# A change to a kernel

A Trainium2 kernel in raw Bass. Each change is traced through the code before it is run; then its result is given, and at the end why.

## The inputs

From the reference program:

~~~python
kernel_name = 'mk_sandwich_d2_jaxref_r8_48b1c0'
~~~

The reference program's inputs, by name, type and shape:

~~~text
L0_attn_x: float32 [2, 1024, 128]
L0_attn_mem: float32 [64, 128]
L0_attn_wq: float32 [128, 128]
L0_attn_wk: float32 [128, 128]
L0_attn_wv: float32 [128, 128]
L0_attn_wo: float32 [128, 128]
L0_attn_w1: float32 [512, 128]
L0_attn_b1: float32 [512]
L0_attn_w2: float32 [128, 512]
L0_attn_b2: float32 [128]
L0_attn_lin1: float32 [128, 128]
L0_attn_lin2: float32 [128, 128]
L0_attn_alpha: float32 []
L0_attn_theta: float32 []
L0_ffn_router_w: float32 [8, 128]
L0_ffn_Wg: float32 [8, 352, 128]
L0_ffn_Wu: float32 [8, 352, 128]
L0_ffn_Wd: float32 [8, 128, 352]
L1_attn_Wd_q_w: float32 [128, 64]
L1_attn_Wd_q_b: float32 [64]
L1_attn_Wu_q_w: float32 [64, 128]
L1_attn_Wu_q_b: float32 [128]
L1_attn_Wq_r_w: float32 [64, 128]
L1_attn_Wq_r_b: float32 [128]
L1_attn_Wk_r_w: float32 [128, 128]
L1_attn_Wk_r_b: float32 [128]
L1_attn_Wd_kv_w: float32 [128, 64]
L1_attn_Wd_kv_b: float32 [64]
L1_attn_Wu_k_w: float32 [64, 128]
L1_attn_Wu_k_b: float32 [128]
L1_attn_Wu_v_w: float32 [64, 128]
L1_attn_Wu_v_b: float32 [128]
L1_attn_Wo_w: float32 [128, 128]
L1_attn_Wo_b: float32 [128]
L1_ffn_W_r: float32 [128, 128]
L1_ffn_W_k: float32 [128, 128]
L1_ffn_W_v: float32 [128, 128]
L1_ffn_mu_r: float32 [128]
L1_ffn_mu_k: float32 [128]
~~~

## The kernel

This version passes the check below. Parts that the changes do not touch are left out, as marked.

~~~python
from contextlib import ExitStack
import numpy as np
import concourse.bass as bass
from concourse import mybir
F32 = mybir.dt.float32
BF16 = mybir.dt.bfloat16
U32 = mybir.dt.uint32
ALU = mybir.AluOpType
ACT = mybir.ActivationFunctionType
AX = mybir.AxisListType
P = 128
B, S, D = 2, 1024, 128
# ... lines 13 to 16 left out
TOK = B * S
# ... lines 18 to 21 left out
KW = P + WIN
PADC = P * (T0 + 1)
E, TOPK, I = 8, 2, 352
NH1, DH1 = 16, 8
DC = 64
NB = 512
# ... lines 28 to 45 left out
        self.sem, self.n = sem, 0
    def add(self, ins):
        self.n += 1
        ins.then_inc(self.sem, 1)
        return self.n
def build(nc, packA, packB, packC, x_in, mem, out):
# ... lines 52 to 55 left out
    with ctx:
        def sb(name, shape, dt=F32, c=ctx):
            return c.enter_context(nc.sbuf_tensor(name, shape, dt))
        def sem(name):
            return ctx.enter_context(nc.semaphore(name))
# ... lines 61 to 63 left out
        def w(name):
            for off, t in held:
                if name in off:
                    a, n = off[name]
                    return t[:, a:a + n]
# ... lines 69 to 74 left out
        ps = ctx.enter_context(nc.psum_tensor("ps", [P, 8, NB], F32))
# ... lines 76 to 84 left out
        XNT = sb("XNT", [P, TOK])
# ... lines 86 to 117 left out
def residual_norm(nc, sems, ident, ps, X, Y, mv, XNT, epsc, number, out=None):
    NJ = TT // 4
    with ExitStack() as c:
        def sb(name, shape, dt=F32):
            return c.enter_context(nc.sbuf_tensor("r%d_" % number + name, shape, dt))
# ... lines 123 to 205 left out
                        ins.then_inc(sems["turned"], 1)
# ... lines 207 to 214 left out
def first_layer(nc, sem, w, ident, idb, ps, X, Y, y_stat, epsc, WA, WB, packA, packB, x_in, mem,
                loaded_a, loaded_b, loaded_x):
    SCALE = 1.0 / float(np.sqrt(DH0).astype(np.float32))
    with ExitStack() as c0:
        def sb(name, shape, dt=F32):
            return c0.enter_context(nc.sbuf_tensor(name, shape, dt))
# ... lines 221 to 225 left out
        with ExitStack() as c:
            def sbi(name, shape, dt=F32):
                return c.enter_context(nc.sbuf_tensor(name, shape, dt))
# ... lines 229 to 241 left out
            mem_in, dve_done, var_ready, std_ready = (sem("mem_in"), sem("l0_dve_done"), sem("l0_var_ready"),
                                                      sem("l0_std_ready"))
            x_padded = sem("x_padded")
            xn_ready, turned, xt_ready = sem("l0_xn_ready"), sem("l0_turned"), sem("l0_xt_ready")
            qk_ready, q_out, k_out, v_ready, v_out = (sem("qk_ready"), sem("q_out"), sem("k_out"), sem("v_ready"),
# ... lines 247 to 250 left out
            with nc.Block() as block:
# ... lines 252 to 277 left out
                def _(dve):
                    chain = Count(dve_done)
# ... lines 280 to 298 left out
                    dve.wait_ge(dve_done, chain.add(dve.tensor_copy(b1h[:, 0, :], b1)))
                    chain.add(dve.tensor_copy(b1s[0:1, :], b1h[0:1, 0, :]))
                    dve.wait_ge(dve_done, chain.add(dve.tensor_tensor(b1t[:, 0, :], b1, b1h[:, 0, :], ALU.subtract)))
                    dve.wait_ge(dve_done, chain.add(dve.tensor_copy(b1h[:, 1, :], b1t[:, 0, :])))
                    chain.add(dve.tensor_copy(b1s[32:33, :], b1h[32:33, 1, :]))
                    dve.wait_ge(dve_done, chain.add(dve.tensor_tensor(b1t[:, 1, :], b1t[:, 0, :], b1h[:, 1, :], ALU.subtract)))
                    dve.wait_ge(dve_done, chain.add(dve.tensor_copy(b1s[64:65, :], b1t[64:65, 1, :])))
                    dve.wait_ge(dve_done, chain.add(dve.tensor_scalar(nwoT[:, :], w("woT"), -1.0, None, ALU.mult)))
                @block.scalar
                def _(act):
# ... lines 309 to 311 left out
                    act.activation(std[:, :, :], mv[:, :, 1:2], ACT.Sqrt, bias=epsc[:, :]).then_inc(std_ready, 1)
                    for j in range(5):
                        act.wait_ge(turned, j + 1)
                        n = NB if j < 4 else P
                        act.activation(XT[:, NPM + NB * j:NPM + NB * j + n], ps[:, j % 2, 0:n], ACT.Copy).then_inc(xt_ready, 1)
                    act.wait_ge(loaded_a, 16)
                    for j in range(5):
                        n = NB if j < 4 else PADC - 4 * NB
                        act.wait_ge(qk_ready, 2 * j + 1)
                        act.activation(QT[:, NB * j:NB * j + n], ps[:, 2 + j % 2, 0:n], ACT.Copy).then_inc(q_out, 1)
                        act.wait_ge(qk_ready, 2 * j + 2)
# ... lines 323 to 327 left out
                    for j in range(5):
                        act.wait_ge(v_ready, j + 1)
                        m = min(4, T0 + 1 - 4 * j)
                        act.activation(V[:, 4 * j:4 * j + m, :],
                                       ps[:, 6 + j % 2, 0:m * P].rearrange("p (t d) -> p t d", d=P),
                                       ACT.Copy).then_inc(v_out, 1)
                    act.wait_ge(v_out, 5)
                @block.tensor
                def _(pe):
                    pe.wait_ge(loaded_a, 16)
                    pe.wait_ge(mem_in, 32)
                    for t in range(T0):
# ... lines 340 to 343 left out
                        if t % 4 == 3 or t == T0 - 1:
                            ins.then_inc(turned, 1)
                    pe.wait_ge(x_padded, 2)
                    for j in range(5):
# ... lines 348 to 352 left out
                        pe.matmul(ps[:, 2 + j % 2, 0:n], w("wqT"), XT[:, NB * j:NB * j + n], start=True, stop=True).then_inc(qk_ready, 1)
                        pe.matmul(ps[:, 4 + j % 2, 0:n], w("wkT"), XT[:, NB * j:NB * j + n], start=True, stop=True).then_inc(qk_ready, 1)
# ... lines 355 to 375 left out
            SB = (0, 1)
            OB, ZB, HB, EB = 2, 3, 4, 5
            with nc.Block() as block:
                @block.tensor
                def _(pe):
                    pe.wait_ge(cast, 4)
                    for s in range(T0 + 2):
                        t, g, l = s, s - 1, s - 2
                        if t < T0:
# ... lines 385 to 388 left out
                            for k in range(2):
                                dst = ps[:, SB[k], 0:2 * KW]
# ... lines 391 to 393 left out
                            ins.then_inc(q["s_ready"], 1)
# ... lines 395 to 448 left out
                def _(act):
                    for s in range(T0 + 1):
# ... lines 451 to 456 left out
                        if t < T0:
# ... lines 458 to 461 left out
                            for h in range(NH0):
                                act.activation(Pm[:, h, :], ps[:, SB[h // 2], KW * (h % 2):KW * (h % 2 + 1)], ACT.Exp,
                                               bias=nbias[:, h:h + 1], scale=SCALE,
# ... lines 465 to 471 left out
                        if t < T0:
# ... lines 473 to 475 left out
                            act.activation(PTB[:, :, :], ps[0:WIN, SB[1], :].rearrange("p (k n) -> p k n", k=NH0),
                                           ACT.Copy).then_inc(q["ptb_out"], 1)
                        if 0 <= g < T0:
# ... lines 479 to 481 left out
                            act.activation(errT[:, :], ps[:, EB, P:2 * P], ACT.Copy).then_inc(q["errt_ready"], 1)
                        if t < T0:
# ... lines 484 to 486 left out
                            act.activation(Osb[:, :], ps[:, OB, 0:P], ACT.Copy).then_inc(q["osb_ready"], 1)
                @block.vector
                def _(dve):
                    dve.wait_ge(x_in_ready, 16)
                    for s in range(T0 + 1):
                        t, g = s, s - 1
                        if t < T0:
                            dve.wait_ge(q["s_ready"], t + 1)
# ... lines 495 to 501 left out
                            dve.tensor_scalar(nbias[:, :], nmax[:, t % 2, :], SCALE, None, ALU.mult).then_inc(q["nbias_ready"], 1)
                        if 0 <= g < T0:
# ... lines 504 to 507 left out
                            dve.scalar_tensor_tensor(out=H2[:, :], in0=Th[:, :], scalar=1.0, in1=ps[:, ZB, :],
                                                     op0=ALU.add, op1=ALU.mult).then_inc(q["h_ready"], 1)
                            dve.wait_ge(q["h_ready"], g + 1)
                            dve.scalar_tensor_tensor(out=U[:, :], in0=Th[:, :], scalar=1.0, in1=H2[:, :],
                                                     op0=ALU.subtract, op1=ALU.mult).then_inc(q["u_done"], 1)
# ... lines 513 to 521 left out
                        if 0 <= g < T0:
# ... lines 523 to 530 left out
                            dve.scalar_tensor_tensor(out=W2[:, :], in0=Th[:, :], scalar=2.0, in1=U[:, :],
                                                     op0=ALU.mult, op1=ALU.subtract).then_inc(q["w_done"], 1)
                        if t < T0:
                            dve.wait_ge(q["osb_ready"], t + 1)
                            dve.tensor_tensor(OT[:, P * t:P * (t + 1)], Osb[:, :], ps[:, OB, P:2 * P], ALU.mult).then_inc(q["ot_ready"], 1)
                        if 0 <= g < T0:
# ... lines 537 to 541 left out
                            dve.scalar_tensor_tensor(out=dz[:, :], in0=W2[:, :], scalar=2.0, in1=ps[:, ZB, :],
                                                     op0=ALU.add, op1=ALU.mult).then_inc(q["dz_ready"], 1)
# ... lines 544 to 553 left out
def updated_mlp(nc, sem, w, ident, ps, XT, OT, dzsum, errsum, G1, G2, Y, y_stat, loaded_b):
    with ExitStack() as c:
        def sb(name, shape, dt=F32):
            return c.enter_context(nc.sbuf_tensor("um_" + name, shape, dt))
# ... lines 558 to 566 left out
        dve_done, bsum_ready, g2t_ready, g2s_ready, new_ready = (sem("um_dve_done"), sem("um_bsum_ready"),
# ... lines 568 to 570 left out
        g_psum, tanh_ready, mg_ready, turned, y_ready = (sem("um_g_psum"), sem("um_tanh_ready"), sem("um_mg_ready"),
                                                         sem("um_turned"), sem("um_y_ready"))
        a_done = sem("um_a_done")
        NJ = TOK // NB
        cols = [SM * (j // 2) + NPM + NB * (j % 2) for j in range(NJ)]
        with nc.Block() as block:
            @block.vector
            def _(dve):
                chain = Count(dve_done)
# ... lines 580 to 583 left out
                dve.wait_ge(dve_done, chain.n)
# ... lines 585 to 588 left out
                dve.wait_ge(dve_done, chain.n)
                dve.scalar_tensor_tensor(out=w1n[:, :], in0=G1, scalar=nth[:, 2:3], in1=w1k[:, :],
                                         op0=ALU.mult, op1=ALU.add).then_inc(new_ready, 1)
                dve.wait_ge(bsum_ready, 1)
                dve.scalar_tensor_tensor(out=b1n[:, :], in0=ps[:, 0, 0:HC], scalar=nth[:, 2:3], in1=b1k[:, :],
                                         op0=ALU.mult, op1=ALU.add).then_inc(new_ready, 1)
                dve.scalar_tensor_tensor(out=b2n[:, :], in0=ps[:, 0, HC:HC + 1], scalar=nth[:, 0:1], in1=b2k[:, :],
                                         op0=ALU.mult, op1=ALU.add).then_inc(new_ready, 1)
                dve.wait_ge(g2t_ready, 1)
                dve.scalar_tensor_tensor(out=w2n[:, :], in0=ps[:, 1, :], scalar=nth[:, 1:2], in1=w2k[:, :],
                                         op0=ALU.mult, op1=ALU.add).then_inc(new_ready, 1)
                for j in range(NJ):
# ... lines 601 to 607 left out
                    dve.scalar_tensor_tensor(out=a1[:, :], in0=t1[:, :], scalar=1.0, in1=swaT[:, :],
                                             op0=ALU.add, op1=ALU.mult).then_inc(a_done, 1)
                    dve.wait_ge(tanh_ready, 2 * j + 2)
                    dve.wait_ge(mem_ready, j + 1)
                    dve.scalar_tensor_tensor(out=a2[:, :], in0=t2[:, :], scalar=1.0, in1=memT[:, :],
                                             op0=ALU.add, op1=ALU.mult).then_inc(a_done, 1)
                    dve.wait_ge(a_done, 2 * j + 2)
                    if j:
                        dve.wait_ge(turned, j)
# ... lines 617 to 624 left out
            def _(pe):
# ... lines 626 to 643 left out
                for j in range(NJ):
# ... lines 645 to 662 left out
                    ins.then_inc(turned, 1)
# ... lines 664 to 666 left out
            def _(act):
                act.wait_ge(new_ready, 4)
                for j in range(NJ):
                    for k in range(HC):
# ... lines 671 to 673 left out
                        act.activation(hT[:, k, :], ps[:, k, :], ACT.Silu, bias=b1n[:, k:k + 1]).then_inc(h_ready, 1)
# ... lines 675 to 678 left out
                    act.activation(memT[:, :], ps[:, 4, :], ACT.Identity, bias=b2n[:, :]).then_inc(mem_ready, 1)
# ... lines 680 to 683 left out
                    act.wait_ge(turned, j + 1)
# ... lines 685 to 687 left out
def wait(eng, sem, value):
    if isinstance(value, int) and value <= 0:
        return
    eng.wait_ge(sem, value)
def experts(nc, sem, w, ident, ps, XNT, Y, y_stat, loaded_b, WC, packC, loaded_c):
    with ExitStack() as c:
        def sb(name, shape, dt=F32):
            return c.enter_context(nc.sbuf_tensor("ex_" + name, shape, dt))
# ... lines 696 to 699 left out
        dve_done, logits_ready, d_ready, e_ready = sem("ex_dve_done"), sem("ex_logits_ready"), sem("ex_d_ready"), sem("ex_e_ready")
        with nc.Block() as block:
            @block.sync
            def _(sp):
                sp.dma_start(WC[:, :], packC).then_inc(loaded_c, 16)
            @block.tensor
            def _(pe):
                pe.wait_ge(loaded_b, 16)
                for t in range(TT):
                    ins = pe.matmul(ps[:, 0, E * t:E * (t + 1)], XNT[:, P * t:P * (t + 1)], w("routerT"), start=True, stop=True)
# ... lines 710 to 715 left out
            def _(dve):
                chain = Count(dve_done)
                def then(ins):
                    dve.wait_ge(dve_done, chain.add(ins))
                dve.wait_ge(logits_ready, 1)
                then(dve.tensor_copy(L[:, :, :], ps[:, 0, 0:TT * E].rearrange("p (t e) -> p t e", e=E)))
                for t in range(TT):
                    n = chain.add(dve.max(M8[:, t, :], L[:, t, :]))
                dve.wait_ge(dve_done, n)
                for t in range(TT):
                    n = chain.add(dve.max_index(I8[:, t, :], M8[:, t, :], L[:, t, :]))
                then(dve.tensor_tensor(dd[:, :, :], M8[:, :, 1:2], M8[:, :, 0:1], ALU.subtract))
                dve.nop().then_inc(d_ready, 1)
                dve.wait_ge(e_ready, 1)
                then(dve.tensor_scalar(dn[:, :, :], ee[:, :, :], 1.0, None, ALU.add))
                then(dve.reciprocal(w1[:, :, :], dn[:, :, :]))
                then(dve.tensor_tensor(w2[:, :, :], ee[:, :, :], w1[:, :, :], ALU.mult))
                then(dve.tensor_copy(IF[:, :, :], I8[:, :, 0:2]))
                no = w("expert_no").unsqueeze(1).to_broadcast([P, TT, E])
                for k, (cc, CC, ww) in enumerate(((c1, C1, w1), (c2, C2, w2))):
                    then(dve.tensor_tensor(cc[:, :, :], IF[:, :, k:k + 1].to_broadcast([P, TT, E]), no, ALU.is_equal))
                    then(dve.tensor_tensor(CC[:, :, :], cc[:, :, :], ww[:, :, :].to_broadcast([P, TT, E]), ALU.mult))
                then(dve.tensor_tensor(COMB[:, :, :], C1[:, :, :], C2[:, :, :], ALU.add))
        NJ, NC = TOK // NB, E * I // P
# ... lines 740 to 744 left out
        ct_psum, ct_out, comb_out, cb_ready, gu_ready, silu_ready, cw_ready, mixed, h_ready, down_done, yt_out, turned, y_out = (
            sem("ex_" + n) for n in ("ct_psum ct_out comb_out cb_ready gu_ready silu_ready cw_ready mixed h_ready down_done yt_out "
                                     "turned y_out").split())
# ... lines 748 to 762 left out
        with nc.Block() as block:
            @block.tensor
            def _(pe):
                pe.transpose(ps[:, TB, 0:P], COMB[:, :, :].rearrange("p t e -> p (t e)"), ident).then_inc(ct_psum, 1)
                def gate_up(i, ch):
                    n = NC * i + ch
                    x = XNT[:, bass.ds(NB * i, NB)]
# ... lines 770 to 773 left out
                def down(i, ch):
                    wait(pe, h_ready, NC * i + ch + 1)
                    if ch == 0:
                        wait(pe, yt_out, i)
                    pe.matmul(ps[:, YB, :], wd[:, D * ch:D * (ch + 1)], h[:, ch % 2, :], start=(ch == 0),
                              stop=(ch == NC - 1)).then_inc(down_done, 1)
                def turn(i):
# ... lines 781 to 786 left out
                    ins.then_inc(turned, 1)
                def body(i, first):
                    for ch in range(NC):
                        gate_up(i, ch)
                        if ch >= 2:
                            down(i, ch - 2)
                        elif not first:
                            down(i - 1, NC + ch - 2)
# ... lines 795 to 800 left out
                for ch in (NC - 2, NC - 1):
                    down(NJ - 1, ch)
                turn(NJ - 1)
            @block.scalar
            def _(act):
                act.wait_ge(ct_psum, 1)
                act.activation(combT[:, :], ps[:, TB, 0:P], ACT.Copy).then_inc(ct_out, 1)
                def sum_out(i):
                    wait(act, down_done, NC * (i + 1))
                    wait(act, turned, i)
                    act.activation(yT[:, :], ps[:, YB, :], ACT.Copy).then_inc(yt_out, 1)
                def y_of(i):
                    wait(act, turned, i + 1)
                    act.activation(Y[:, bass.ds(4 * i, 4), :], ps[:, TB, :].rearrange("p (t d) -> p t d", d=D),
                                   ACT.Copy).then_inc(y_out, 1)
# ... lines 816 to 831 left out
            def _(pool):
                def body(i):
                    for ch in range(NC):
# ... lines 835 to 839 left out
                        pool.tensor_tensor(cw[:, ch % 2, :], sg[:, ch % 2, :], CB[:, e, :], ALU.mult).then_inc(cw_ready, 1)
# ... lines 841 to 844 left out
            def _(dve):
                def body(i, first, last):
                    for ch in range(NC):
                        n = NC * i + ch
                        _, rest = owners(ch)
                        wait(dve, cw_ready, n + 1)
                        if rest:
                            e, a, b = rest
                            wait(dve, silu_ready, n + 1)
                            wait(dve, cb_ready, 16 * (E * i + e + 1))
                            dve.tensor_tensor(cw[a:b, ch % 2, :], sg[a:b, ch % 2, :], CB[a:b, e, :], ALU.mult).then_inc(mixed, 1)
# ... lines 856 to 858 left out
                        dve.tensor_tensor(h[:, ch % 2, :], cw[:, ch % 2, :], ps[:, UB + ch % 4, :], ALU.mult).then_inc(h_ready, 1)
# ... lines 860 to 865 left out
                body(0, True, False)
                with dve.Fori(1, NJ - 1) as i:
                    body(i, False, False)
                body(NJ - 1, False, True)
                dve.wait_ge(y_out, NJ)
                y_stat.block(dve, Y, NJ - 1)
                y_stat.wait_all(dve)
            @block.sync
            def _(sp):
                sp.wait_ge(ct_out, 1)
                for j in range(NJ):
                    sp.dma_start(comb[j, :, :, :].rearrange("e t p -> t e p"), combT[4 * E * j:4 * E * (j + 1), :]).then_inc(comb_out, 16)
                sp.wait_ge(comb_out, 16 * NJ)
                def body(i):
                    for e in range(E):
                        wait(sp, cb_ready, 16 * (E * i + e))
                        wait(sp, h_ready, NC * (i - 1) + last_chunk(e) + 1)
                        src = comb[bass.ds(i, 1), e, :, :].rearrange("o t p -> (o t p)")
                        sp.dma_start(CB[:, e, :], src.partition_broadcast(P)).then_inc(cb_ready, 16)
                for i in range(NJ):
                    body(i)
                sp.wait_ge(cb_ready, 16 * E * NJ)
def second_attention(nc, sem, w, ident, idb, ps, XNT, Y, y_stat, loaded_c):
    NG = B * NH1 // 4
    KC = S // P
    SCALE = 1.0 / float(np.sqrt(np.float32(NH1 + DC + DC)))
    NR, MR = 9 * DH1, 96
    KR = MR + 3
    NQ = 3
    with ExitStack() as c0:
        def sb(name, shape, dt=F32):
            return c0.enter_context(nc.sbuf_tensor("sa_" + name, shape, dt))
        VA = sb("VA", [P, NG, KC, 4, DH1 + 1])
        ATT = sb("ATT", [P, B, KC, 4, 4 * DH1])
        parts_q = nc.dram_tensor("parts_q", [NG, 3, 4 * DH1, S], BF16, kind="Internal").ap()
# ... lines 901 to 909 stand in the diff
                sp.wait_ge(st_ready, 2 * (IT * (g - NQ + 1) + 3))
            for i in range(3):
                for j in range(3):
                    r = DH1 * (3 * i + j)
                    for dst, parts, k in ((QS, parts_q, i), (KS, parts_k, j)):
                        src = parts[g, k, :, :] if isinstance(g, int) else parts[bass.ds(g, 1), k, :, :].rearrange("o f n -> (o f) n")
                        sp.dma_start(dst[r:r + DH1, bass.ds(g % NQ, 1), :, :].rearrange("d o h n -> d (o h) n"),
                                     src.rearrange("(h d) n -> d h n", d=DH1)).then_inc(stacked, 16)
# ... lines 918 to 993 stand in the diff
                            ins = dve.tensor_tensor(VA[:, 4 * b:4 * b + 4, kc + n, :, 0:DH1],
                                                    ps[:, 7, P * n:P * (n + 1)].rearrange("p (g h d) -> p g h d", h=4, d=DH1),
                                                    w("b_uv_row").rearrange("p (g h d) -> p g h d", h=4, d=DH1), ALU.add)
# ... lines 997 to 1002 stand in the diff
                    for j in range(NJ):
                        b, pos = j // 2, slice(NB * (j % 2), NB * (j % 2 + 1))
                        for k, parts in enumerate((parts_q, parts_k)):
# ... lines 1006 to 1027 stand in the diff
        def items(last):
            out = []
            for s in range(SLOTS):
                out.append(("scores", s // 4, s % 4))
                if s == 1:
                    out.append(("maxima", 0, 3))
                if s in (10, 18, 26) and not last:
                    out.append(("maxima", 1, s // 8 - 1))
            return out
        def item_count(g, k, half=1):
            return 2 * (IT * g + 3 + k) + half + 1
        def slot_count(g, s, half=1, last=False):
            return item_count(g, items(last).index(("scores", s // 4, s % 4)), half)
        def maxima_item(g, h):
            if h == 3:
                return item_count(g, 2)
            if isinstance(g, int) and g == 0:
                return 2 * (h + 1)
            return item_count(g - 1, items(False).index(("maxima", 1, h)))
        def sums_in_slot(s):
            if s == 0:
                return [(1, KC - 2, 3)]
            if s in (1, 2):
                return [(1, KC - 1, 2 * s - 2), (1, KC - 1, 2 * s - 1)]
            if s in (6, 7, 8):
                return [(0, 0, s - 6)]
            if s == 9:
                return [(0, 0, 3), (0, 1, 0)]
            return [(0, (s - 5) // 4, (s - 5) % 4)] if s > 9 else []
# ... lines 1057 to 1082 stand in the diff
                        wait(pe, stacked, 16 * NSTACK * (g + 1))
                    wait(pe, smax_done, SLOTS * g + x - 1)
                    for n in range(2):
                        ins = pe.matmul(ps[:, 2 * (x % 2) + n, :], QS[0:MR, bass.ds(par, 1), h, P * qt:P * (qt + 1)].rearrange("p o n -> p (o n)"),
                                        KS[0:MR, bass.ds(par, 1), h, NB * n:NB * (n + 1)].rearrange("p o n -> p (o n)"),
                                        start=True, stop=True)
                    ins.then_inc(s_ready, 1)
                def maxima_rows(g, h, at):
                    wait(pe, ms_ready, 4 * g + h + 1)
                    for n in range(2):
                        wait(pe, st_used, at + n - 2)
                        for qt in range(4 * n, 4 * n + 4):
                            ins = pe.matmul(ps[0:KR, ST + n, P * (qt % 4):P * (qt % 4 + 1)], MS[:, h % 2, qt, :], idb[:, :],
                                            start=True, stop=True)
                        ins.then_inc(st_ready, 1)
                def key_scores(g, kc, h, at):
                    par = g % NQ
                    if kc == 0:
                        wait(pe, st_used, maxima_item(g, h))
                    for n in range(2):
                        wait(pe, st_used, at + n - 2)
                        pe.matmul(ps[:, ST + n, :], KS[0:KR, bass.ds(par, 1), h, P * kc:P * (kc + 1)].rearrange("p o n -> p (o n)"),
                                  QS[0:KR, bass.ds(par, 1), h, NB * n:NB * (n + 1)].rearrange("p o n -> p (o n)"),
                                  start=True, stop=True).then_inc(st_ready, 1)
                def values(g, kc, q, last=False):
                    if q == 0:
                        wait(pe, st_used, slot_count(g, 4 * kc + 3, 1, last))
                    if kc == 0:
                        wait(pe, vg_ready, g + 1)
                        wait(pe, rd_ready, 4 * (g - 1) + (4 if q > 1 else 2))
                    for h in range(4):
                        ins = pe.matmul(ps[32 * h:32 * (h + 1), PV + q // 2, NQR * (q % 2):NQR * (q % 2 + 1)], VG[:, kc, h, :],
                                        PR[:, kc % 2, h, NQR * q:NQR * (q + 1)], start=(kc == 0 and q % 2 == 0),
                                        stop=(kc == KC - 1), tile_position=(0, 32 * h), skip_group_check=True)
                    ins.then_inc(pv_done, 1)
                def turn(g, n):
                    wait(pe, ou_ready, 2 * g + n + 1)
                    for qt in range(4):
                        ins = pe.transpose(ps[:, PV + n, P * qt:P * (qt + 1)], OU[:, NB * n + P * qt:NB * n + P * (qt + 1)], ident)
                    ins.then_inc(turned, 1)
                def body(g, first, last):
                    s = 0
                    for k, (kind, kc, h) in enumerate(items(last)):
# ... lines 1126 to 1138 left out
                for h in range(4):
                    for qt in range(KC):
                        row_scores(0, KC * h + qt)
# ... lines 1142 to 1147 left out
                values(NG - 1, KC - 2, 3, True)
                for q in range(4):
                    values(NG - 1, KC - 1, q, True)
                for n in range(2):
                    turn(NG - 1, n)
            @block.scalar
            def _(act):
                def rows_out(g, h, at):
                    for n in range(2):
                        act.wait_ge(st_ready, at + n)
                        act.activation(QS[MR:KR, bass.ds(g % NQ, 1), h, NB * n:NB * (n + 1)], ps[MR:KR, ST + n, :].unsqueeze(1),
                                       ACT.Copy).then_inc(st_used, 1)
                def sums_out(g, n):
                    wait(act, pv_done, SLOTS * g + 4 * (KC - 1) + 2 * (n + 1))
                    act.activation(OU[:, NB * n:NB * (n + 1)], ps[:, PV + n, :], ACT.Copy).then_inc(ou_ready, 1)
                def body(g, first, last):
                    s = 0
                    for k, (kind, kc, h) in enumerate(items(last)):
                        at = item_count(g, k, 0)
                        if kind == "maxima":
                            rows_out(g + kc, h, at)
                            continue
                        for n in range(2):
                            act.wait_ge(st_ready, at + n)
                            wait(act, pv_done, SLOTS * g + 4 * (kc - 2) + 2 * (n + 1))
                            act.activation(PR[:, kc % 2, h, NB * n:NB * (n + 1)], ps[:, ST + n, :], ACT.Exp,
                                           scale=SCALE).then_inc(st_used, 1)
                        if s in (2, 3) and not first:
                            sums_out(g - 1, s - 2)
                        s += 1
                for h in range(3):
                    rows_out(0, h, 2 * h + 1)
                body(0, True, False)
                with act.Fori(1, NG - 1) as g:
                    body(g, False, False)
                body(NG - 1, False, True)
                for n in range(2):
# ... lines 1185 to 1191 stand in the diff
                    if qt == 0:
                        wait(dve, small_done, 4 * (4 * g + h) - 12)
                    dve.tensor_reduce(MX[:, h, qt, :], ps[:, 2 * (x % 2):2 * (x % 2) + 2, :], AX.X, ALU.max).then_inc(smax_done, 1)
                def split_maxima(g, h):
                    par, base = h % 2, 4 * (4 * g + h)
                    wait(dve, smax_done, SLOTS * g + KC * (h + 1))
                    if not (isinstance(g, int) and g == 0 and h < 2):
                        wait(dve, st_ready, maxima_item(g, h - 2) if h >= 2 else maxima_item(g - 1, h + 2))
                    dve.tensor_reduce(NM[:, :], MX[:, h, :, :], AX.X, ALU.max, negate=True).then_inc(small_done, 1)
                    dve.wait_ge(small_done, base + 1)
                    dve.tensor_copy(MS[:, par, :, MR:MR + 1], NM[:, :].unsqueeze(2)).then_inc(small_done, 1)
                    dve.wait_ge(small_done, base + 2)
                    dve.tensor_tensor(R1[:, :].unsqueeze(2), NM[:, :].unsqueeze(2), MS[:, par, :, MR:MR + 1], ALU.subtract).then_inc(small_done, 1)
                    dve.wait_ge(small_done, base + 3)
                    dve.tensor_copy(MS[:, par, :, MR + 1:MR + 2], R1[:, :].unsqueeze(2)).then_inc(small_done, 1)
                    dve.wait_ge(small_done, base + 4)
                    dve.tensor_tensor(MS[:, par, :, MR + 2:MR + 3], R1[:, :].unsqueeze(2), MS[:, par, :, MR + 1:MR + 2],
                                      ALU.subtract).then_inc(ms_ready, 1)
                def divide(g, n):
                    wait(dve, turned, 2 * g + n + 1)
                    sums = ps[:, PV + n, :].rearrange("p (q h d) -> p q h d", h=4, d=32)
                    rd = RD[:, 4 * n:4 * n + 4, :].unsqueeze(3)
                    dve.reciprocal(rd, sums[:, :, :, DH1:DH1 + 1]).then_inc(rd_ready, 1)
                    dve.wait_ge(rd_ready, 4 * g + 2 * n + 1)
                    dve.tensor_tensor(ATT[:, bass.ds(g // 4, 1), 4 * n:4 * n + 4, bass.ds(g % 4, 1), :].rearrange("p o q r (h d) -> p (o q r) h d", h=4),
                                      sums[:, :, :, 0:DH1], rd.to_broadcast([P, 4, 4, DH1]), ALU.mult).then_inc(rd_ready, 1)
                def body(g, first, last):
                    for x in range(SLOTS):
                        if not last:
                            row_maxima(g + 1, x)
                            if x % KC == KC - 1:
                                split_maxima(g + 1, x // KC)
                        if x in (4, 5) and not first:
                            divide(g - 1, x - 4)
                for x in range(SLOTS):
                    row_maxima(0, x)
                    if x % KC == KC - 1:
                        split_maxima(0, x // KC)
# ... lines 1230 to 1235 left out
                dve.wait_ge(rd_ready, 4 * NG)
        attT = sb("attT", [P, 2, 4, P])
        t_ready, t_out, o_ready, y_ready = sem("so_t_ready"), sem("so_t_out"), sem("so_o_ready"), sem("so_y_ready")
        with nc.Block() as block:
            @block.tensor
            def _(pe):
                for j in range(TT // 4):
                    wait(pe, t_out, j - 1)
                    for n in range(4):
                        b, qt = (4 * j + n) // KC, (4 * j + n) % KC
# ... lines 1246 to 1253 left out
            def _(act):
                for j in range(TT // 4):
                    act.wait_ge(t_ready, j + 1)
                    wait(act, o_ready, j - 1)
                    act.activation(attT[:, j % 2, :, :], ps[:, j % 2, :].rearrange("p (t d) -> p t d", d=P), ACT.Copy).then_inc(t_out, 1)
# ... lines 1259 to 1267 left out
def channel_mix(nc, sem, w, ident, ps, XNT, Y, y_stat):
    NJ = TOK // NB
    with ExitStack() as c:
        def sb(name, shape, dt=F32):
            return c.enter_context(nc.sbuf_tensor("cm_" + name, shape, dt))
# ... lines 1273 to 1277 left out
        rk_ready, r_out, k_out, ka_ready, v_ready, o_ready, turned, y_ready = (
            sem("cm_" + n) for n in "rk_ready r_out k_out ka_ready v_ready o_ready turned y_ready".split())
        with nc.Block() as block:
            @block.vector
            def _(dve):
                dve.tensor_scalar(om[:, 0:1], w("mu_r"), -1.0, 1.0, ALU.mult, ALU.add).then_inc(one_minus, 1)
                dve.tensor_scalar(om[:, 1:2], w("mu_k"), -1.0, 1.0, ALU.mult, ALU.add).then_inc(one_minus, 1)
                dve.wait_ge(one_minus, 2)
                dve.wait_ge(zero, 4)
                for b in range(B):
                    for n, dst in enumerate((pr, pk)):
                        dve.tensor_scalar(dst[:, S * b + 1:S * (b + 1)], XNT[:, S * b:S * (b + 1) - 1], om[:, n:n + 1], None,
                                          ALU.mult).then_inc(shifted, 1)
                for b in range(B):
                    for h in range(2):
                        a = S * b + NB * h
                        dve.wait_ge(shifted, 2 * (b + 1))
                        for mu, p, x in (("mu_r", pr, xr), ("mu_k", pk, xk)):
                            dve.scalar_tensor_tensor(out=x[:, a:a + NB], in0=XNT[:, a:a + NB], scalar=w(mu), in1=p[:, a:a + NB],
                                                     op0=ALU.mult, op1=ALU.add).then_inc(mixed, 1)
                for j in range(NJ):
                    dve.wait_ge(k_out, j + 1)
                    wait(dve, v_ready, j - 1)
                    dve.tensor_tensor(ka[:, j % 2, :], kr[:, j % 2, :], kr[:, j % 2, :], ALU.mult).then_inc(ka_ready, 1)
                    dve.wait_ge(v_ready, j + 1)
                    dve.wait_ge(r_out, j + 1)
                    wait(dve, turned, j - 1)
                    dve.tensor_tensor(o[:, j % 2, :], r[:, j % 2, :], ps[:, 4 + j % 2, :], ALU.mult).then_inc(o_ready, 1)
# ... lines 1306 to 1312 left out
            def _(pool):
                for b in range(B):
                    for dst in (pr, pk):
                        pool.memset(dst[:, S * b:S * b + 1], 0.0).then_inc(zero, 1)
            @block.tensor
            def _(pe):
# ... lines 1319 to 1325 left out
                for j in range(NJ):
# ... lines 1327 to 1335 left out
                    ins.then_inc(turned, 1)
            @block.scalar
            def _(act):
                for j in range(NJ):
# ... lines 1340 to 1344 left out
                    act.wait_ge(turned, j + 1)
                    act.activation(Y[:, 4 * j:4 * j + 4, :], ps[:, 6 + j % 2, :].rearrange("p (t d) -> p t d", d=D),
                                   ACT.Copy).then_inc(y_ready, 1)
# ... lines 1348 to 1356 left out
def _layout(x):
# ... lines 1358 to 1388 left out
    cos, sin = np.cos(angle).astype(np.float32), np.sin(angle).astype(np.float32)
    sin_signed = np.repeat(sin.T, 2, axis=0)
    sin_signed[0::2] = -sin_signed[0::2]
    q = {k[8:]: v for k, v in g.items() if k.startswith("L1_attn_")}
    cc = {
        "Wdown": np.concatenate([q["Wd_q_w"], q["Wd_kv_w"]], 1),
        "Wuq": low(q["Wu_q_w"]), "Wqr": low(q["Wq_r_w"]), "Wqr_sw": low(q["Wq_r_w"][:, pair]),
        "Wuk": high(q["Wu_k_w"]), "Wkr": q["Wk_r_w"], "Wkr_sw": q["Wk_r_w"][:, pair], "Wuv": high(q["Wu_v_w"]),
        "b_down": col(np.concatenate([q["Wd_q_b"], q["Wd_kv_b"]])), "b_uq": col(q["Wu_q_b"]), "b_qr": col(q["Wq_r_b"]),
        "b_qr_sw": col(q["Wq_r_b"][pair]), "b_uk": col(q["Wu_k_b"]), "b_kr": col(q["Wk_r_b"]), "b_kr_sw": col(q["Wk_r_b"][pair]),
        "b_uv_row": rows(q["Wu_v_b"]), "WoL1": q["Wo_w"], "b_o_row": rows(q["Wo_b"]),
        "cos": np.repeat(cos.T, 2, axis=0), "sin": sin_signed,
# ... lines 1401 to 1424 left out
~~~

## The check

Each version is built for the chip and then run in the instruction-level simulator with its race detector on. The run must end, and the outputs must be finite and agree with the reference within bounds. A version can fail by a data race, a semaphore race, a deadlock, NaN or inf, wrong values, a read of memory that it has not written, or a refusal by the build. The simulator fills memory that was never written with NaN and refuses most reads of bytes that still belong to an earlier tile.

## Change 1, to the kernel above

~~~diff
--- before.py
+++ after.py
@@ -901,9 +901,15 @@
         parts_k = nc.dram_tensor("parts_k", [NG, 3, 4 * DH1, S], BF16, kind="Internal").ap()
         QS, KS = sb("QS", [P, NQ, 4, S], BF16), sb("KS", [P, NQ, 4, S], BF16)
         rows_set, parts_out, att_ready = sem("sa_rows_set"), sem("sa_parts_out"), sem("sa_att_ready")
-        stacked, st_ready = sem("sa_stacked"), sem("sm_st_ready")
+        VG = sb("VG", [P, KC, 4, 32])
+        MS = sb("MS", [P, 2, KC, KR], BF16)
+        stacked, st_ready, zeroed = sem("sa_stacked"), sem("sm_st_ready"), sem("sm_zeroed")
         NSTACK = 2 * 9
         IT = 4 * KC + 4
+        def stack_rows(pool, n):
+            for k, (dst, a, b, value) in enumerate(((QS, 64, MR, 0.0), (KS, 64, MR, 0.0), (KS, MR, KR, 1.0))):
+                pool.wait_ge(rows_set, 1 + 3 * n + k)
+                pool.memset(dst[a:b, n, :, :], value).then_inc(rows_set, 1)
         def stack(sp, g):
             wait(sp, stacked, 16 * NSTACK * g)
             if not (isinstance(g, int) and g < NQ):
@@ -918,76 +924,96 @@
         with ExitStack() as c:
             def sbi(name, shape, dt=F32):
                 return c.enter_context(nc.sbuf_tensor("sp_" + name, shape, dt))
-            CT = sbi("CT", [P, NB])
-            r1, r2, r3, qk = (sbi(n, [P, NB]) for n in ("r1", "r2", "r3", "qk"))
-            rest = sbi("rest", [P, NB])
-            SPL = sbi("SPL", [P, 2, 3, NB], BF16)
-            ct_psum, ct_ready, q_psum, k_psum, v_psum, q_read, k_read, v_read, dve_done, split = (
-                sem("sp_" + n) for n in "ct_psum ct_ready q_psum k_psum v_psum q_read k_read v_read dve_done split".split())
+            CT = sbi("CT", [P, 2, NB])
+            r1, r2, r3 = (sbi(n, [P, NB]) for n in ("r1", "r2", "r3"))
+            qk, rest = sbi("qk", [P, 2, NB]), sbi("rest", [P, 2, NB])
+            SPL = sbi("SPL", [P, 2, 2, 3, NB], BF16)
+            ct_psum, ct_ready, q_psum, k_psum, v_psum, q_read, k_read, v_read, dve_done = (
+                sem("sp_" + n) for n in "ct_psum ct_ready q_psum k_psum v_psum q_read k_read v_read dve_done".split())
+            qk_ready, first_part, rest_ready, second_part, split = (
+                sem("sp_" + n) for n in "qk_ready first_part rest_ready second_part split".split())
             NJ = TOK // NB
             with nc.Block() as block:
                 @block.gpsimd
                 def _(pool):
                     pool.memset(VA[:, :, :, :, DH1:DH1 + 1], 1.0).then_inc(rows_set, 1)
-                    k = 0
-                    for n in range(NQ):
-                        for dst, a, b, value in ((QS, 64, MR, 0.0), (KS, 64, MR, 0.0), (KS, MR, KR, 1.0)):
-                            k += 1
-                            pool.wait_ge(rows_set, k)
-                            pool.memset(dst[a:b, n, :, :], value).then_inc(rows_set, 1)
+                    stack_rows(pool, 0)
+                    pool.wait_ge(rows_set, 4)
+                    pool.memset(VG[:, :, :, :], 0.0).then_inc(zeroed, 1)
+                    pool.memset(MS[:, :, :, :], 0.0).then_inc(zeroed, 1)
+                    pool.wait_ge(zeroed, 2)
                 @block.tensor
                 def _(pe):
+                    def down(j):
+                        wait(pe, ct_ready, j)
+                        pe.matmul(ps[:, 0, :], w("Wdown"), XNT[:, NB * j:NB * (j + 1)], start=True, stop=True).then_inc(ct_psum, 1)
                     pe.wait_ge(loaded_c, 16)
+                    down(0)
                     for j in range(NJ):
-                        x = XNT[:, NB * j:NB * (j + 1)]
-                        wait(pe, ct_ready, j)
-                        pe.matmul(ps[:, 0, :], w("Wdown"), x, start=True, stop=True).then_inc(ct_psum, 1)
+                        x, ct = XNT[:, NB * j:NB * (j + 1)], CT[:, j % 2, :]
+                        if j + 1 < NJ:
+                            down(j + 1)
+                        pe.wait_ge(ct_ready, j + 1)
+                        wait(pe, q_read, j)
+                        for n, name in ((2, "Wqr"), (3, "Wqr_sw"), (1, "Wuq")):
+                            ins = pe.matmul(ps[:, n, :], w(name), ct, start=True, stop=True)
+                        ins.then_inc(q_psum, 1)
                         wait(pe, k_read, j)
                         pe.matmul(ps[:, 5, :], w("Wkr"), x, start=True, stop=True)
                         pe.matmul(ps[:, 6, :], w("Wkr_sw"), x, start=True, stop=True)
-                        pe.wait_ge(ct_ready, j + 1)
-                        wait(pe, q_read, j)
-                        for n, name in ((2, "Wqr"), (3, "Wqr_sw"), (1, "Wuq")):
-                            ins = pe.matmul(ps[:, n, :], w(name), CT[:, :], start=True, stop=True)
-                        ins.then_inc(q_psum, 1)
-                        pe.matmul(ps[:, 4, :], w("Wuk"), CT[:, :], start=True, stop=True).then_inc(k_psum, 1)
+                        pe.matmul(ps[:, 4, :], w("Wuk"), ct, start=True, stop=True).then_inc(k_psum, 1)
                         wait(pe, v_read, j)
                         for n in range(4):
-                            ins = pe.matmul(ps[:, 7, P * n:P * (n + 1)], CT[:, P * n:P * (n + 1)], w("Wuv"), start=True, stop=True)
+                            ins = pe.matmul(ps[:, 7, P * n:P * (n + 1)], CT[:, j % 2, P * n:P * (n + 1)], w("Wuv"), start=True, stop=True)
                         ins.then_inc(v_psum, 1)
                 @block.scalar
                 def _(act):
+                    def compressed(j):
+                        act.wait_ge(ct_psum, j + 1)
+                        wait(act, v_psum, j - 1)
+                        act.activation(CT[:, j % 2, :], ps[:, 0, :], ACT.Identity, bias=w("b_down")).then_inc(ct_ready, 1)
+                    compressed(0)
                     for j in range(NJ):
-                        act.wait_ge(ct_psum, j + 1)
-                        wait(act, v_psum, j)
-                        act.activation(CT[:, :], ps[:, 0, :], ACT.Identity, bias=w("b_down")).then_inc(ct_ready, 1)
+                        if j + 1 < NJ:
+                            compressed(j + 1)
+                        for k in range(2):
+                            u = 2 * j + k
+                            act.wait_ge(qk_ready, u + 1)
+                            wait(act, parts_out, 16 * 8 * (j - 1))
+                            act.activation(SPL[:, j % 2, k, 0, :], qk[:, u % 2, :], ACT.Copy).then_inc(first_part, 1)
+                            act.wait_ge(rest_ready, u + 1)
+                            act.activation(SPL[:, j % 2, k, 1, :], rest[:, u % 2, :], ACT.Copy).then_inc(second_part, 1)
                 @block.vector
                 def _(dve):
                     chain = Count(dve_done)
-                    def then(ins):
-                        dve.wait_ge(dve_done, chain.add(ins))
+                    def third_part(u):
+                        dve.wait_ge(second_part, u + 1)
+                        dve.tensor_tensor(SPL[:, (u // 2) % 2, u % 2, 2, :], rest[:, u % 2, :], SPL[:, (u // 2) % 2, u % 2, 1, :],
+                                          ALU.subtract).then_inc(split, 1)
                     dve.wait_ge(rows_set, 1)
                     for j in range(NJ):
                         pos = slice(NB * (j % 2), NB * (j % 2 + 1))
                         cos, sin = w("cos")[:, pos], w("sin")[:, pos]
                         for k, (bank, psum, read, bs) in enumerate((((1, 2, 3), q_psum, q_read, ("b_uq", "b_qr", "b_qr_sw")),
                                                                     ((4, 5, 6), k_psum, k_read, ("b_uk", "b_kr", "b_kr_sw")))):
+                            u = 2 * j + k
                             dve.wait_ge(psum, j + 1)
+                            wait(dve, qk_ready, u)
                             chain.add(dve.scalar_tensor_tensor(out=r1[:, :], in0=ps[:, bank[1], :], scalar=w(bs[1]), in1=cos,
                                                                op0=ALU.add, op1=ALU.mult))
-                            then(dve.scalar_tensor_tensor(out=r2[:, :], in0=ps[:, bank[2], :], scalar=w(bs[2]), in1=sin,
-                                                          op0=ALU.add, op1=ALU.mult))
-                            ins = dve.scalar_tensor_tensor(out=r3[:, :], in0=ps[:, bank[0], :], scalar=w(bs[0]), in1=r1[:, :],
-                                                           op0=ALU.add, op1=ALU.add)
-                            ins.then_inc(read, 1)
+                            n = chain.add(dve.scalar_tensor_tensor(out=r2[:, :], in0=ps[:, bank[2], :], scalar=w(bs[2]), in1=sin,
+                                                                   op0=ALU.add, op1=ALU.mult))
+                            dve.wait_ge(dve_done, n - 1)
+                            dve.scalar_tensor_tensor(out=r3[:, :], in0=ps[:, bank[0], :], scalar=w(bs[0]), in1=r1[:, :],
+                                                     op0=ALU.add, op1=ALU.add).then_inc(read, 1)
                             dve.wait_ge(read, j + 1)
-                            then(dve.tensor_tensor(qk[:, :], r3[:, :], r2[:, :], ALU.add))
-                            wait(dve, parts_out, 16 * 8 * j)
-                            then(dve.tensor_copy(SPL[:, k, 0, :], qk[:, :]))
-                            then(dve.tensor_tensor(rest[:, :], qk[:, :], SPL[:, k, 0, :], ALU.subtract))
-                            then(dve.tensor_copy(SPL[:, k, 1, :], rest[:, :]))
-                            dve.tensor_tensor(SPL[:, k, 2, :], rest[:, :], SPL[:, k, 1, :], ALU.subtract).then_inc(split, 1)
-                            dve.wait_ge(split, 2 * j + k + 1)
+                            wait(dve, first_part, u - 1)
+                            dve.tensor_tensor(qk[:, u % 2, :], r3[:, :], r2[:, :], ALU.add).then_inc(qk_ready, 1)
+                            if u:
+                                third_part(u - 1)
+                            dve.wait_ge(first_part, u + 1)
+                            wait(dve, split, u - 1)
+                            dve.tensor_tensor(rest[:, u % 2, :], qk[:, u % 2, :], SPL[:, j % 2, k, 0, :], ALU.subtract).then_inc(rest_ready, 1)
                         dve.wait_ge(v_psum, j + 1)
                         b, kc = j // 2, 4 * (j % 2)
                         for n in range(4):
@@ -997,6 +1023,8 @@
                             if n < 3:
                                 chain.add(ins)
                         ins.then_inc(v_read, 1)
+                    third_part(2 * NJ - 1)
+                    dve.wait_ge(split, 2 * NJ)
                     dve.wait_ge(v_read, NJ)
                 @block.sync
                 def _(sp):
@@ -1006,22 +1034,20 @@
                             sp.wait_ge(split, 2 * j + k + 1)
                             for g in range(4):
                                 sp.dma_start(parts[4 * b + g, :, :, pos].rearrange("i f n -> f i n"),
-                                             SPL[4 * DH1 * g:4 * DH1 * (g + 1), k, :, :]).then_inc(parts_out, 16)
+                                             SPL[4 * DH1 * g:4 * DH1 * (g + 1), j % 2, k, :, :]).then_inc(parts_out, 16)
                         if j == 1:
                             sp.wait_ge(parts_out, 16 * 8 * 2)
                             sp.wait_ge(rows_set, 1 + 3)
                             stack(sp, 0)
                     sp.wait_ge(parts_out, 16 * 8 * NJ)
-        VG = sb("VG", [P, KC, 4, 32])
         PR = sb("PR", [P, 2, 4, S])
         OU = sb("OU", [P, S])
         MX = sb("MX", [P, 4, KC, 2])
         NM, R1, R2 = sb("NM", [P, KC]), sb("R1", [P, KC]), sb("R2", [P, KC])
-        MS = sb("MS", [P, 2, KC, KR], BF16)
         RD = sb("RD", [P, KC, 4])
         (st_used, pv_done, s_ready, smax_done, ms_ready, vg_ready, ou_ready, turned, small_done,
-         rd_ready, zeroed) = (sem("sm_" + n) for n in
-                              "st_used pv_done s_ready smax_done ms_ready vg_ready ou_ready turned small_done rd_ready zeroed".split())
+         rd_ready) = (sem("sm_" + n) for n in
+                              "st_used pv_done s_ready smax_done ms_ready vg_ready ou_ready turned small_done rd_ready".split())
         SLOTS = 4 * KC
         ST, PV = 4, 6
         NQR = S // 4
@@ -1057,26 +1083,25 @@
         with nc.Block() as block:
             @block.sync
             def _(sp):
-                sp.wait_ge(rows_set, 1 + 3 * NQ)
                 for g in range(1, NQ):
+                    sp.wait_ge(rows_set, 1 + 3 * (g + 1))
                     stack(sp, g)
                 with sp.Fori(NQ, NG) as g:
                     stack(sp, g)
             @block.gpsimd
             def _(pool):
-                pool.memset(VG[:, :, :, :], 0.0).then_inc(zeroed, 1)
-                pool.memset(MS[:, :, :, :], 0.0).then_inc(zeroed, 1)
-                pool.wait_ge(zeroed, 2)
                 def values(g):
                     wait(pool, pv_done, SLOTS * g)
                     pool.tensor_copy(VG[:, :, :, 0:DH1 + 1],
                                      VA[:, bass.ds(g, 1), :, :, :].rearrange("p o k h d -> p (o k) h d")).then_inc(vg_ready, 1)
                 values(0)
+                for n in range(1, NQ):
+                    stack_rows(pool, n)
+                pool.wait_ge(rows_set, 1 + 3 * NQ)
                 with pool.Fori(1, NG) as g:
                     values(g)
             @block.tensor
             def _(pe):
-                pe.wait_ge(zeroed, 2)
                 def row_scores(g, x):
                     h, qt, par = x // KC, x % KC, g % NQ
                     if x == 0:
@@ -1185,7 +1210,6 @@
                     sums_out(NG - 1, n)
             @block.vector
             def _(dve):
-                dve.wait_ge(zeroed, 2)
                 def row_maxima(g, x):
                     h, qt = x // KC, x % KC
                     wait(dve, s_ready, SLOTS * g + x + 1)
~~~

### Trace

**Step 1. Hunks in order.**
- - Hunk 1: VG and MS move up within the c0 scope, `zeroed` is created there, and `stack_rows(pool, n)` is added on `rows_set`.
- Hunk 2: the `sp_` buffers CT, qk and rest get two slots. SPL becomes [P, 2, 2, 3, NB]. Semaphores `qk_ready first_part rest_ready second_part` are new. The pool zeroes slot 0, VG and MS. PE runs `down` one trip ahead. ScalarE takes the first two parts of each split, while VectorE keeps the rest and the third part.
- Hunk 3: a last `third_part(2 * NJ - 1)` and a `split` wait are added.
- Hunk 4: the DMA source becomes `SPL[..., j % 2, k, :, :]`; the old places of VG, MS and `zeroed` go.
- Hunk 5: sync waits on `rows_set` per g, the pool fills slots 1 and 2 after `values(0)`, and PE's `zeroed` wait goes.
- Hunk 6: VectorE's `zeroed` wait goes.

**Step 2. `rows_set`.** The VA memset gives 1. `stack_rows(pool, 0)` waits 1, 2, 3 and reaches 4, and the pool waits for 4. In the second block n=1 waits 4, 5, 6 and reaches 7; n=2 waits 7, 8, 9 and reaches 10. Sync waits `1 + 3 * (g + 1)`, which is 7 for g=1 and 10 for g=2. Each wait has one set of increments that can meet it. The overlap of the memset on rows 64:96 with DMA rows 64:72 is ordered by those waits, and PE reads after `stacked`. ScalarE's `rows_out` writes QS partitions 96:99, outside the QS memset.

**Step 3. The removed `zeroed` waits.** The pool now executes `pool.wait_ge(zeroed, 2)` before the first block ends. VG, MS and VA are used in the next block, after all engines have met at the block boundary. The expert code hands COMB over in the same way. The pool's own VG copy comes after the awaited memset. Nothing is open here.

**Step 4. Space.** The `sp_` scope was 2048+6144+2048+2048+6144 = 18432 bytes per partition and becomes 4096+6144+4096+4096+12288 = 30720. VG and MS now stand beside it. The later scope holds PR (32768) and OU (4096) beside the same VG and MS, so it is still larger; the peak does not move.

**Step 5. PE against ScalarE on CT and bank 0.** `down(1)` waits `ct_ready` 1, and `down(3)` waits 3, so bank 0 has been read each time. `compressed(2)` waits `v_psum` 1. That matmul is the last reader of CT[0] from trip 0, and the Trainium skill's TensorE page says that matmuls complete in program order. `compressed(3)` waits `v_psum` 2. Banks 1 to 3 are guarded by `q_read`, 4 to 6 by `k_read`, 7 by `v_read`.

**Step 6. Does the weaker `dve.wait_ge(dve_done, n - 1)` leave r2 open?** For u=0, r1 is count 1 and r2 is count 2; the wait is for 1, enough for r3 to read r1. The qk add reads r2 after `dve.wait_ge(read, j + 1)`, which the r3 instruction meets. VectorE is a strict FIFO, and the VectorE page measured that one intervening op removes a stale same-engine read. PE rewrites bank 3 or 6 only after the same `read`. In channel_mix, `dve.wait_ge(shifted, 2 * (b + 1))` is a like partial count over issued VectorE ops. This place looks sound.

**Step 7. VectorE and ScalarE slots.** At u=2, qk[0] is rewritten after `first_part` 1. The old VectorE reader, rest u=0, was covered by `second_part` 1 in `third_part(0)`. Rest[0] is rewritten after `split` 1, and ScalarE's reading is covered by `second_part` 1. r2 and r3 are rewritten after `wait(dve, qk_ready, u)`. At the end, `third_part(7)` brings `split` to 8 and is awaited.

**Step 8. Deadlock?** Trip 0: `compressed(1)` needs `ct_psum` 2, which needs only `ct_ready` 1. ScalarE u=0 needs `qk_ready` 1 and then `rest_ready` 1, which needs `first_part` 1, already given. Trip 2: `compressed(3)` needs PE to finish trip 1, hence `q_read`, `k_read` and `v_read` 1, all met. The wait for `parts_out` 128 needs `split` 2, given by `third_part(1)` during u=2, ahead of ScalarE's u=4. The last trip is alike with 256. No cycle appears.

**Step 9. Is the `parts_out` count exact now?** Sync issues, per (j, k), four DMAs of 16 each after `sp.wait_ge(split, 2*j + k + 1)`. Trip 0 gives 128 and trip 1 gives another 128. Sync has no wait on `parts_out` between trip 0 and trip 1; the first is at the end of j=1, for 256.
Before the change VectorE waited `16 * 8 * j` before writing SPL of trip j. At j=1 it waited for 128, so `split` 3 could not rise, and no DMA of trip 1 could be issued, until all of trip 0 had landed.
Now ScalarE waits `16 * 8 * (j - 1)`. At j=0 and j=1 that is 0 or less, and `wait` returns. At j=2 it is 128.

**Step 10. What can have been issued by then?** ScalarE u=4 first waits `qk_ready` 5. VectorE gives this after its u=3 pass, which contains `third_part(2)`, so `split` is already 3. Sync may therefore have issued the four k=0 DMAs of trip 1. The increments in flight can total 192, with the wait at 128. After `third_part(3)` the k=1 DMAs may follow too, making 256.
The DMA page says that completion is not FIFO per issuing engine. It warns that two DMAs in flight on one semaphore let a wait pass before the earlier has landed. For example, seven trip-0 DMAs give 112, and one finished trip-1 DMA gives 16: the total is 128 while the eighth trip-0 DMA still reads SPL[:, 0, ...]. ScalarE then overwrites `SPL[:, 0, 0, 0, :]`.
Can some other wait save it? Neither `first_part`, `qk_ready` nor `split` follows the completion of a DMA. Nothing closes it.

**Step 11. The other `parts_out` waits.** ScalarE j=3 waits 256. Sync itself waits 256 at the end of j=1 before issuing trip 2, so exactly trips 0 and 1 can meet that wait. The final wait is for everything issued. Only the j=2 wait is ambiguous.

**Step 12. Weighing.** The `rows_set`, space, slot and PSUM changes hold, and no deadlock is seen. The j=2 wait on `parts_out` at 128 can be met by increments of trip-1 DMAs, an ambiguity present in the program's order whatever the timing. The SPL overwrite is its consequence, and wrong values would need unlucky timing. The forecast is a semaphore race reported on `sp_`-stage `parts_out`, with a data race on SPL as the second possibility.

Verdict before the run: it fails with a semaphore race (chance of passing: 10 in 100).

### Result

The version failed with a semaphore race.

~~~text
SemaphoreRace: Activation (I-4853) waits for semaphore $197 sa_parts_out >= 128, which can be met by SP (I-5006) (incremented it to 16), SP (I-5007) (incremented it to 32), SP (I-5008) (incremented it to 48), SP (I-5009) (incremented it to 64), SP (I-5011) (incremented it to 80), SP (I-5012) (incremented it to 96), SP (I-5013) (incremented it to 112), SP (I-5014) (incremented it to 128) and also by SP (I-5011) (incremented it to 80), SP (I-5012) (incremented it to 96), SP (I-5013) (incremented it to 112), SP (I-5014) (incremented it to 128), SP (I-5016) (incremented it to 144), SP (I-5017) (incremented it to 160), SP (I-5018) (incremented it to 176), SP (I-5019) (incremented it to 192): on hardware the wait may pass after either.
~~~

## Trying a fix

Steps 9 and 10 found this: the wait for 128 is ScalarE's at `j=2`; I-5006 to I-5014 are trip 0's eight DMAs, and I-5011 to I-5019 replace trip 0's first four by trip 1's `k=0` four. Sync must await each trip before issuing the next.

~~~diff
--- before.py
+++ after.py
@@ -1031,4 +1031,5 @@
                     for j in range(NJ):
                         b, pos = j // 2, slice(NB * (j % 2), NB * (j % 2 + 1))
+                        wait(sp, parts_out, 16 * 8 * j)
                         for k, parts in enumerate((parts_q, parts_k)):
                             sp.wait_ge(split, 2 * j + k + 1)
~~~

Trip 1's increments now come after sync has seen all 128 of trip 0, so ScalarE's wait for 128 has one set that meets it; 256 and 384 are alike. Sync waits only for DMAs it has issued, so no cycle arises, and no semaphore or space is added. SPL keeps two slots. The remaining risk is a second fault hidden behind the first, such as in the weaker `dve_done` wait or in the second block. Chance of passing: 88 in 100.

The patched version failed with a data race.

~~~text
RaceCondition: Serialization hazard (Pool instruction with Q7 core 4 writing SBUF partitions 64-79 then Pool instruction with Q7 core 0 writing SBUF partitions 64-79): the earlier instruction is Pool instruction #152 and engine Pool is only synchronized with Pool instructions through #151 when the current instruction issues; two Q7 cores both reading, or both writing, the same 16 SBUF partitions at the same time can corrupt data and hang the Pool engine (seen on trn2 hardware). Make the Pool engine wait for the earlier instruction's completion before it issues the current one.
Earlier instruction:
I-5253 :  PL TensorCopy out=[dt.float32@sa_VG_set:[[1024, 128], [32, 32], [1, 9]]] in=[dt.float32@sa_VA_set:[[2304, 128], [1, 288]]]  update:S[sm_vg_ready]++1
Current instruction:
[cut]
~~~

### A second try, on top of the first

The `parts_out` message is gone; a second fault of the change, hidden until now, shows. I-5253, Pool instruction #152, is the copy into VG of `values(0)`, where Q7 core 4 writes partitions 64-79. The current instruction is cut from the message; from the code it is likely the QS memset of `stack_rows(pool, 1)`. That operand starts at partition 64, so core 0 serves 64-79. Its only wait is `rows_set` 4, which the first block already met, so Pool is synchronized through #151 alone. The change set this off by moving the memsets of slots 1 and 2 behind `values(0)`. The repair must await the copy's own increment, `vg_ready` 1, once before the loop. The later memsets follow `rows_set` 4 to 9 one by one, and the wait for 10 precedes the loop of copies. In the first block `rows_set` 1 and 4 already separate the differing starts.

~~~diff
--- before.py
+++ after.py
@@ -1097,4 +1097,5 @@
                                      VA[:, bass.ds(g, 1), :, :, :].rearrange("p o k h d -> p (o k) h d")).then_inc(vg_ready, 1)
                 values(0)
+                pool.wait_ge(vg_ready, 1)
                 for n in range(1, NQ):
                     stack_rows(pool, n)
~~~

Pool issues the first memset from partition 64 only once the copy has completed, so no two cores meet on partitions 64-79. Only `values(0)` can bring `vg_ready` to 1, and its wait `pv_done >= 0` is skipped, so no cycle arises. Sync's waits for 7 and 10 are still met. Every other change of start partition on Pool that the change made has its wait. A third fault further on in the run remains possible. Chance of passing: 88 in 100.

The patched version passed the check.

The run confirms both waits in the simulator; the patched version was not run on a chip. The faults are cured, but sync's wait adds more order than needed: trip 1's DMAs no longer overlap trip 0's, nor trip 3's trip 2's. "Sync must await each trip" is too strict: by the rule one semaphore per slot would also do. "`rows_set` 1 and 4 already separate the differing starts": 3 also does.

## Why change 1 failed

A count shows that earlier DMAs have landed only if no other increment can stand in for theirs. The DMA page gives the reason: completion is not FIFO per issuing engine. An uncounted increment is safe when it is ordered after the wait, or after the increments that the wait counted; sync's wait supplies the second.

In the passing kernel VectorE waited `16 * 8 * j` before it wrote SPL, so no trip-1 DMA could be issued until trip 0 had landed. By that page a chip could overwrite SPL under a running DMA; this was not run.

The second fault has its own rule. Q7 cores are counted from the operand's start partition, and issue order on Pool does not hold one core back for another, so where differing start partitions put two cores on the same 16 partitions, both reading or both writing, Pool must be synchronized with the earlier one's completion before it issues the later one, for example by a wait on the earlier one, an explicit drain or a block boundary between them. That the current instruction is the QS memset is inferred from the code, since the message is cut. Before the change all nine row memsets stood in the first block, and the block boundary kept them from the copy into VG.

The trace in hindsight. Steps 9 and 10 decided the first fault and hold: 192 is possible against 128. The message's alternative omits the four k=0 DMAs of trip 0, where step 10's example omits one. Step 11's reading, that the j=3 wait is safe because SP itself waits for 256 first, agrees with the code. The second fault was not foreseen: steps 2 and 3 count `rows_set` and order the copy after the VG memset, but do not compare the copy's start partition with that of the memset after it. Step 12's statement that the `rows_set` changes hold was therefore false, and step 3's "Nothing is open here" is true only of the removed `zeroed` waits. The pass of the patched version supports the closings on space, bank reuse and deadlock in the simulator.

To carry over. When a double-buffering change delays a wait on a DMA semaphore, list every DMA that increments it; if one that the wait does not count is ordered neither after the wait nor after the counted increments, the count does not show which DMAs landed: separate semaphores for the slots cure this, and so does an issuer that awaits the earlier trip, among other ways. When Pool compute work moves, compare its start partition and its range of partitions with those of every earlier Pool instruction not yet awaited.
